# Re-timed software pipeline: earlier, more finely spread unit front stages and a longer-spaced expert (MoE) stage schedule

A Trainium2 kernel in raw Bass, reviewed for correctness before it was run.

## The reference

~~~python
import numpy as np
import jax
import jax.numpy as jnp
def _softmax(x, axis=-1):
    return jax.nn.softmax(x, axis=axis)
def _gelu(x):
    return jax.nn.gelu(x, approximate=True)
def _silu(x):
    return jax.nn.silu(x)
def _sigmoid(x):
    return jax.nn.sigmoid(x)
def _layernorm(x, axis=-1, eps=1e-05):
    m = jnp.mean(x, axis=axis, keepdims=True)
    v = jnp.var(x, axis=axis, keepdims=True)
    return (x - m) / jnp.sqrt(v + eps)
def _scatter_add(tgt, idx, src, axis=0):
    return tgt.at[idx].add(src)
def _segment_sum(src, seg, n):
    return jax.ops.segment_sum(src, seg, n)
kernel_name = 'mk_prb_d1_jaxref_r8_3e673c'
def setup_inputs(seed: int=0):
    np.random.seed(seed)
    _w = jnp.asarray
    def _L0_attn_setup():
        import jax, jax.numpy as jnp
        from jax import lax
        import numpy as np
        D_MODEL, D_STATE, D_CONV, EXPAND = (128, 16, 4, 2)
        D_INNER = EXPAND * D_MODEL
        DT_RANK = (D_MODEL + 15) // 16
        B, L = (2, 256)
        def layernorm(x, g, b, eps=1e-05):
            mu = jnp.mean(x, -1, keepdims=True)
            var = jnp.mean((x - mu) ** 2, -1, keepdims=True)
            return (x - mu) * lax.rsqrt(var + eps) * g + b
        def mamba(x, in_w, conv_w, conv_b, x_w, dt_w, dt_b, A_log, Dp, out_w):
            Bb, Ll, _ = x.shape
            xz = x @ in_w.T
            xi, z = jnp.split(xz, 2, axis=-1)
            xc = jnp.transpose(xi, (0, 2, 1))
            xc = lax.conv_general_dilated(xc, conv_w[:, None, :], (1,), [(D_CONV - 1, 0)], dimension_numbers=('NCH', 'OIH', 'NCH'), feature_group_count=D_INNER)
            xc = xc + conv_b[None, :, None]
            xi = jax.nn.silu(jnp.transpose(xc, (0, 2, 1)))
            dbc = xi @ x_w.T
            dt, Bm, Cm = jnp.split(dbc, [DT_RANK, DT_RANK + D_STATE], axis=-1)
            delta = jax.nn.softplus(dt @ dt_w.T + dt_b)
            A = -jnp.exp(A_log)
            def step(h, inp):
                d_t, B_t, C_t, u_t = inp
                dA = jnp.exp(d_t[..., None] * A)
                h = h * dA + (d_t * u_t)[..., None] * B_t[:, None, :]
                y = jnp.einsum('bdn,bn->bd', h, C_t)
                return (h, y)
            h0 = jnp.zeros((Bb, D_INNER, D_STATE), x.dtype)
            _, ys = lax.scan(step, h0, (jnp.swapaxes(delta, 0, 1), jnp.swapaxes(Bm, 0, 1), jnp.swapaxes(Cm, 0, 1), jnp.swapaxes(xi, 0, 1)))
            y = jnp.swapaxes(ys, 0, 1) + xi * Dp
            y = y * jax.nn.silu(z)
            return y @ out_w.T
        key = jax.random.key(seed)
        ks = jax.random.split(key, 20)
        s = lambda fan: 1.0 / np.sqrt(fan)
        def mamba_params(k):
            kk = jax.random.split(k, 8)
            return dict(in_w=jax.random.normal(kk[0], (2 * D_INNER, D_MODEL)) * s(D_MODEL), conv_w=jax.random.normal(kk[1], (D_INNER, D_CONV)) * s(D_CONV), conv_b=jnp.zeros((D_INNER,)), x_w=jax.random.normal(kk[2], (DT_RANK + 2 * D_STATE, D_INNER)) * s(D_INNER), dt_w=jax.random.normal(kk[3], (D_INNER, DT_RANK)) * s(DT_RANK), dt_b=jax.random.normal(kk[4], (D_INNER,)) * 0.1, A_log=jnp.log(jnp.arange(1, D_STATE + 1, dtype=jnp.float32))[None, :] * jnp.ones((D_INNER, 1)), D=jnp.ones((D_INNER,)), out_w=jax.random.normal(kk[5], (D_MODEL, D_INNER)) * s(D_INNER))
        f = mamba_params(ks[1])
        b = mamba_params(ks[2])
        inp = {'x': jax.random.normal(ks[0], (B, L, D_MODEL)), 'ln_g': jnp.ones((D_MODEL,)), 'ln_b': jnp.zeros((D_MODEL,)), 'combine_w': jax.random.normal(ks[3], (D_MODEL, 2 * D_MODEL)) * s(2 * D_MODEL), 'combine_b': jnp.zeros((D_MODEL,))}
        for name, p in (('f', f), ('b', b)):
            for k2, v in p.items():
                inp[f'{name}_{k2}'] = v
        return inp
    _L0_attn_in = _L0_attn_setup()
    def _L0_ffn_setup():
        import jax, jax.numpy as jnp
        import numpy as np
        S, B, H, I, E = (64, 2, 128, 352, 8)
        key = jax.random.key(seed)
        ks = jax.random.split(key, 5)
        return {'hidden_states': jax.random.normal(ks[0], (S, B, H), dtype=jnp.float32), 'router_w': jax.random.normal(ks[1], (E, H), dtype=jnp.float32) * 0.02, 'gate_w': jax.random.normal(ks[2], (E, I, H), dtype=jnp.float32) * 0.02, 'up_w': jax.random.normal(ks[3], (E, I, H), dtype=jnp.float32) * 0.02, 'down_w': jax.random.normal(ks[4], (E, H, I), dtype=jnp.float32) * 0.02}
    _L0_ffn_in = _L0_ffn_setup()
    _d = {'L0_attn_x': _L0_attn_in['x'], 'L0_attn_ln_g': _L0_attn_in['ln_g'], 'L0_attn_ln_b': _L0_attn_in['ln_b'], 'L0_attn_combine_w': _L0_attn_in['combine_w'], 'L0_attn_combine_b': _L0_attn_in['combine_b'], 'L0_attn_f_in_w': _L0_attn_in['f_in_w'], 'L0_attn_f_conv_w': _L0_attn_in['f_conv_w'], 'L0_attn_f_conv_b': _L0_attn_in['f_conv_b'], 'L0_attn_f_x_w': _L0_attn_in['f_x_w'], 'L0_attn_f_dt_w': _L0_attn_in['f_dt_w'], 'L0_attn_f_dt_b': _L0_attn_in['f_dt_b'], 'L0_attn_f_A_log': _L0_attn_in['f_A_log'], 'L0_attn_f_D': _L0_attn_in['f_D'], 'L0_attn_f_out_w': _L0_attn_in['f_out_w'], 'L0_attn_b_in_w': _L0_attn_in['b_in_w'], 'L0_attn_b_conv_w': _L0_attn_in['b_conv_w'], 'L0_attn_b_conv_b': _L0_attn_in['b_conv_b'], 'L0_attn_b_x_w': _L0_attn_in['b_x_w'], 'L0_attn_b_dt_w': _L0_attn_in['b_dt_w'], 'L0_attn_b_dt_b': _L0_attn_in['b_dt_b'], 'L0_attn_b_A_log': _L0_attn_in['b_A_log'], 'L0_attn_b_D': _L0_attn_in['b_D'], 'L0_attn_b_out_w': _L0_attn_in['b_out_w'], 'L0_ffn_router_w': _L0_ffn_in['router_w'], 'L0_ffn_gate_w': _L0_ffn_in['gate_w'], 'L0_ffn_up_w': _L0_ffn_in['up_w'], 'L0_ffn_down_w': _L0_ffn_in['down_w']}
    _x0 = _d['L0_attn_x']
    _d['L0_attn_x'] = jax.random.normal(jax.random.fold_in(jax.random.key(seed), 1), (8, 512, 128), dtype=_x0.dtype)
    del _x0
    return _d
def reference(L0_attn_x, L0_attn_ln_g, L0_attn_ln_b, L0_attn_combine_w, L0_attn_combine_b, L0_attn_f_in_w, L0_attn_f_conv_w, L0_attn_f_conv_b, L0_attn_f_x_w, L0_attn_f_dt_w, L0_attn_f_dt_b, L0_attn_f_A_log, L0_attn_f_D, L0_attn_f_out_w, L0_attn_b_in_w, L0_attn_b_conv_w, L0_attn_b_conv_b, L0_attn_b_x_w, L0_attn_b_dt_w, L0_attn_b_dt_b, L0_attn_b_A_log, L0_attn_b_D, L0_attn_b_out_w, L0_ffn_router_w, L0_ffn_gate_w, L0_ffn_up_w, L0_ffn_down_w):
    def _L0_attn_ref(x, ln_g, ln_b, combine_w, combine_b, f_in_w, f_conv_w, f_conv_b, f_x_w, f_dt_w, f_dt_b, f_A_log, f_D, f_out_w, b_in_w, b_conv_w, b_conv_b, b_x_w, b_dt_w, b_dt_b, b_A_log, b_D, b_out_w):
        import jax, jax.numpy as jnp
        from jax import lax
        import numpy as np
        D_MODEL, D_STATE, D_CONV, EXPAND = (128, 16, 4, 2)
        D_INNER = EXPAND * D_MODEL
        DT_RANK = (D_MODEL + 15) // 16
        B, L = (2, 256)
        def layernorm(x, g, b, eps=1e-05):
            mu = jnp.mean(x, -1, keepdims=True)
            var = jnp.mean((x - mu) ** 2, -1, keepdims=True)
            return (x - mu) * lax.rsqrt(var + eps) * g + b
        def mamba(x, in_w, conv_w, conv_b, x_w, dt_w, dt_b, A_log, Dp, out_w):
            Bb, Ll, _ = x.shape
            xz = x @ in_w.T
            xi, z = jnp.split(xz, 2, axis=-1)
            xc = jnp.transpose(xi, (0, 2, 1))
            xc = lax.conv_general_dilated(xc, conv_w[:, None, :], (1,), [(D_CONV - 1, 0)], dimension_numbers=('NCH', 'OIH', 'NCH'), feature_group_count=D_INNER)
            xc = xc + conv_b[None, :, None]
            xi = jax.nn.silu(jnp.transpose(xc, (0, 2, 1)))
            dbc = xi @ x_w.T
            dt, Bm, Cm = jnp.split(dbc, [DT_RANK, DT_RANK + D_STATE], axis=-1)
            delta = jax.nn.softplus(dt @ dt_w.T + dt_b)
            A = -jnp.exp(A_log)
            def step(h, inp):
                d_t, B_t, C_t, u_t = inp
                dA = jnp.exp(d_t[..., None] * A)
                h = h * dA + (d_t * u_t)[..., None] * B_t[:, None, :]
                y = jnp.einsum('bdn,bn->bd', h, C_t)
                return (h, y)
            h0 = jnp.zeros((Bb, D_INNER, D_STATE), x.dtype)
            _, ys = lax.scan(step, h0, (jnp.swapaxes(delta, 0, 1), jnp.swapaxes(Bm, 0, 1), jnp.swapaxes(Cm, 0, 1), jnp.swapaxes(xi, 0, 1)))
            y = jnp.swapaxes(ys, 0, 1) + xi * Dp
            y = y * jax.nn.silu(z)
            return y @ out_w.T
        residual = x
        xn = layernorm(x, ln_g, ln_b)
        out_f = mamba(xn, f_in_w, f_conv_w, f_conv_b, f_x_w, f_dt_w, f_dt_b, f_A_log, f_D, f_out_w)
        out_b = mamba(xn[:, ::-1], b_in_w, b_conv_w, b_conv_b, b_x_w, b_dt_w, b_dt_b, b_A_log, b_D, b_out_w)[:, ::-1]
        out = jnp.concatenate([out_f, out_b], axis=-1) @ combine_w.T + combine_b
        return out + residual
    def _L0_ffn_ref(hidden_states, router_w, gate_w, up_w, down_w):
        import jax, jax.numpy as jnp
        import numpy as np
        S, B, H, I, E = (64, 2, 128, 352, 8)
        router_logits = jnp.einsum('sbh,eh->sbe', hidden_states, router_w)
        routing_indices = jnp.argmax(router_logits, axis=-1)
        out = jnp.zeros_like(hidden_states)
        for e in range(E):
            mask = (routing_indices == e)[..., None]
            xe = jnp.where(mask, hidden_states, 0.0)
            g = jnp.einsum('sbh,ih->sbi', xe, gate_w[e])
            u = jnp.einsum('sbh,ih->sbi', xe, up_w[e])
            ye = jnp.einsum('sbi,hi->sbh', jax.nn.silu(g) * u, down_w[e])
            out = out + jnp.where(mask, ye, 0.0)
        return out
    x = L0_attn_x
    xn = _layernorm(x, axis=-1)
    x = x + _L0_attn_ref(xn, L0_attn_ln_g, L0_attn_ln_b, L0_attn_combine_w, L0_attn_combine_b, L0_attn_f_in_w, L0_attn_f_conv_w, L0_attn_f_conv_b, L0_attn_f_x_w, L0_attn_f_dt_w, L0_attn_f_dt_b, L0_attn_f_A_log, L0_attn_f_D, L0_attn_f_out_w, L0_attn_b_in_w, L0_attn_b_conv_w, L0_attn_b_conv_b, L0_attn_b_x_w, L0_attn_b_dt_w, L0_attn_b_dt_b, L0_attn_b_A_log, L0_attn_b_D, L0_attn_b_out_w) + _L0_ffn_ref(xn, L0_ffn_router_w, L0_ffn_gate_w, L0_ffn_up_w, L0_ffn_down_w)
    return x
_drawn_inputs = setup_inputs
def setup_inputs(seed=0):
    import zlib
    import numpy as np
    out = dict(_drawn_inputs(seed))
    spreads = {'L0_attn_ln_g': (1.0, 0.2),
     'L0_attn_ln_b': (0.0, 0.367),
     'L0_attn_combine_b': (0.0, 0.596),
     'L0_attn_f_conv_b': (0.0, 0.7),
     'L0_attn_f_D': (1.0, 0.573),
     'L0_attn_b_conv_b': (0.0, 0.688),
     'L0_attn_b_D': (1.0, 0.6)}
    factors = {'L0_attn_f_dt_b': 13.412,
     'L0_attn_b_dt_b': 13.769,
     'L0_ffn_router_w': 8.0,
     'L0_ffn_gate_w': 8.0,
     'L0_ffn_up_w': 8.0,
     'L0_ffn_down_w': 8.0,
     'L0_attn_f_A_log': 6.144,
     'L0_attn_b_A_log': 4.557}
    for name, (base, spread) in spreads.items():
        noise = np.random.default_rng([zlib.crc32(name.encode()), seed]).standard_normal(out[name].shape)
        drawn = base * np.exp(spread * noise) if base else spread * noise
        out[name] = jnp.asarray(drawn.astype(out[name].dtype))
    for name, factor in factors.items():
        out[name] = (out[name] * factor).astype(out[name].dtype)
    return out
~~~

## The kernel before

This version passed the check below.

~~~python
from contextlib import ExitStack
import concourse.bass as bass
from concourse import mybir
F32 = mybir.dt.float32
I32 = mybir.dt.int32
U32 = mybir.dt.uint32
ALU = mybir.AluOpType
ACT = mybir.ActivationFunctionType
AX_X = mybir.AxisListType.X
P = 128
NB, L, H = 8, 512, 128
KB = L // P
NBLK = NB * KB
DI, DS, DR, NTAP = 256, 16, 8, 4
NDBC = DR + 2 * DS
G, DD = 4, 32
R = DS // G
J = DI // DD
RH = 2
NSTEP = J * R // RH
UNITS = 2 * NB
E, IF, IFP = 8, 352, 384
NCH = IFP // P
NTILE = NBLK + E - 1
EPS = 1e-5
C_ID, C_TRI, C_SEL, C_IOTA, C_THR, C_NOTFIRST, C_TILE = 0, 128, 256, 288, 296, 328, 584
C_END = C_TILE + NTILE
class Flow:
    def __init__(self, sem):
        self.sem, self.value = sem, 0
class Queue:
    def __init__(self, own):
        self.ops, self.own, self.met = [], own, {}
    def wait(self, *marks):
        for mark in marks:
            if mark is None:
                continue
            flow, value = mark
            if self.met.get(id(flow), 0) >= value:
                continue
            self.met[id(flow)] = value
            self.ops.append(lambda e, s=flow.sem, v=value: e.wait_ge(s, v))
    def run(self, fn, signal=True, flow=None, by=1):
        if not signal:
            self.ops.append(fn)
            return None
        flow = flow or self.own
        flow.value += by
        self.ops.append(lambda e: fn(e).then_inc(flow.sem, by))
        return flow, flow.value
    def play(self, e):
        for op in self.ops:
            op(e)
def mamba_moe_kernel(nc, x, in_wT, conv_wT, conv_b, x_wT, dt_wT, dt_b, A_log, Dp, out_w, comb_wT, comb_b,
                     ln_g, ln_b, router_wT, gate_up, down, consts, out):
    ctx = ExitStack()
    with ctx:
        def sb(name, shape, dt=F32):
            return ctx.enter_context(nc.sbuf_tensor(name, shape, dt))
        def flow(name):
            return Flow(ctx.enter_context(nc.semaphore(name)))
        def dram(name, shape, dt=F32):
            return nc.dram_tensor(name, shape, dt, kind="Internal").ap()
        xn_d = dram("xn_scratch", (NBLK * P, H))
        xn2_d = dram("xn2_scratch", (NBLK * P, H))
        base_d = dram("base_scratch", (NBLK * P, H))
        attn_d = dram("attn_scratch", (NBLK * P, H))
        sorted_d = dram("sorted_tokens", (NTILE * P, H))
        ffn_d = dram("sorted_ffn", (NTILE * P, H))
        delta_d = dram("delta_scratch", (2, DD, J, L))
        du_d = dram("du_scratch", (2, DD, J, L))
        dbc_d = dram("dbc_scratch", (2, NDBC, L))
        def by_batch(t, b):
            return t.rearrange("(b k p) h -> b p k h", b=NB, p=P)[b]
        cst = sb("cst", [P, C_END])
        ones = sb("ones", [P, P])
        neg_half = sb("neg_half", [P, KB])
        w_in = sb("w_in", [P, 2, NTAP + 1, DI])
        w_x = sb("w_x", [P, 2, 2, NDBC])
        w_dt = sb("w_dt", [DR, 2, DI])
        diag_D = sb("diag_D", [P, 2, 2, P])
        w_out = sb("w_out", [P, 2, 2, H])
        cols = sb("cols", [P, 16])
        A_sb = sb("A_sb", [P, 2, J, R])
        rw = sb("rw", [P, E])
        comb_bias = sb("comb_bias", [P, H])
        xt = sb("xt", [P, KB, H])
        xn = sb("xn", [P, KB, H])
        xn2 = sb("xn2", [P, KB, H])
        stats = sb("stats", [P, KB, 6])
        moments = sb("moments", [P, KB, 2])
        rstd = sb("rstd", [P, KB])
        rstd2 = sb("rstd2", [P, KB])
        xnT = sb("xnT", [P, L])
        xn2_in = sb("xn2_in", [P, KB, H])
        xpad = sb("xpad", [P, 2, L + 6])
        xi = sb("xi", [P, 2, 2, L])
        tmpA = sb("tmpA", [P, 2, L])
        tmpB = sb("tmpB", [P, 2, L])
        du = tmpB
        zs = sb("zs", [P, 2, 2, L])
        dbc = sb("dbc", [NDBC, L])
        NP = 4
        delta_rep = sb("delta_rep", [P, NP, 2, L])
        du_rep = sb("du_rep", [P, NP, 2, L])
        B_rep = sb("B_rep", [P, 2, R, L])
        C_rep = sb("C_rep", [P, 2, R, L])
        NA, NH, LEAD = 4, 6, 3
        dA = sb("dA", [P, NA, RH * L + 1])
        hs = sb("hs", [P, NH, RH * L])
        yg = sb("yg", [P, 2, 2, L])
        base_in = sb("base_in", [P, KB, H])
        NW = 3
        gu_w = sb("gu_w", [P, NW, 2, IFP])
        dn_w = sb("dn_w", [P, NW, NCH, H])
        xs = sb("xs", [P, 2, H])
        xsT = sb("xsT", [P, 2, P])
        th_f = sb("th_f", [P, 2, IFP])
        act_f = sb("act_f", [P, 2, IFP])
        ys = sb("ys", [P, 2, H])
        fin = (xt, xn)
        attn_in = sb("attn_in", [P, 2, KB, H])
        logits = sb("logits", [P, NBLK, E])
        pos_u = sb("pos_u", [P, NBLK], U32)
        ej_i = sb("ej_i", [P, NTILE], I32)
        small = sb("small", [P, 64])
        def bank(name):
            return ctx.enter_context(nc.psum_tensor(name, [P, 512], F32))
        Y = [bank("y0"), bank("y1")]
        FB = [bank("front0"), bank("front1")]
        MB = bank("mixed")
        GB, UB, TB = bank("gate"), bank("up"), bank("turn")
        pe, act, dve, pool, sp = (Queue(flow("done_" + n)) for n in ("pe", "act", "dve", "pool", "sp"))
        fl = {}
        def dma(dst, src, name, k=0, q=None):
            key = f"dma_{name}{k}"
            if key not in fl:
                fl[key] = flow(key)
            return (q or sp).run(lambda e: e.dma_start(dst, src), flow=fl[key], by=16)
        t = {}
        ident = cst[:, C_ID:C_ID + P]
        tri = cst[:, C_TRI:C_TRI + P]
        sel = cst[:, C_SEL:C_SEL + DD]
        t["cst"] = dma(cst[:, :], consts, "w")
        cwb = delta_rep[:, :, :, :].rearrange("p a b c -> p (a b c)")[:, 0:2 * NTAP * DI].rearrange(
            "p (d k c) -> p d k c", d=2, k=NTAP)
        inw_t = du_rep[:, :, :, :].rearrange("p a b c -> p (a b c)")[:, 0:2 * 2 * DI].rearrange(
            "p (d c) -> p d c", d=2)
        outw_t = hs[:, 0, 0:2 * DI].rearrange("p (d c) -> p d c", d=2)
        combw_t = hs[:, 1, 0:2 * H].rearrange("p (d o) -> p d o", d=2)
        for d in range(2):
            dma(cwb[:, d, :, :], conv_wT[d].rearrange("k c -> (k c)").unsqueeze(0).broadcast_to([P, NTAP * DI]), "w")
            dma(inw_t[:, d, :], in_wT[d], "w")
            dma(w_x[:, d, :, :], x_wT[d], "w")
            dma(w_dt[:, d, :], dt_wT[d], "w")
            dma(cols[:, 2 * d:2 * d + 2], conv_b[d], "w")
            dma(cols[:, 4 + 2 * d:6 + 2 * d], dt_b[d], "w")
            dma(cols[:, 8 + 2 * d:10 + 2 * d], Dp[d], "w")
            dma(A_sb[:, d, :, :], A_log[d], "w")
            dma(outw_t[:, d, :], out_w[d], "w")
            dma(combw_t[:, d, :], comb_wT[:, d, :], "w")
        dma(cols[:, 12:13], ln_g, "w")
        dma(cols[:, 13:14], ln_b, "w")
        dma(rw[:, :], router_wT, "w")
        weights_in = dma(comb_bias[:, :], comb_b.broadcast_to([P, H]), "w")
        def conv_bias(d, h):
            return cols[:, 2 * d + h:2 * d + h + 1]
        def dt_bias(d, h):
            return cols[:, 4 + 2 * d + h:5 + 2 * d + h]
        t["ones"] = dve.run(lambda e: e.memset(ones[:, :], 1.0))
        t["pow"] = dve.run(lambda e: e.memset(neg_half[:, :], -0.5))
        t["xpad0"] = dve.run(lambda e: e.memset(xpad[:, :, :], 0.0))
        t["dA0"] = dve.run(lambda e: e.memset(dA[:, :, :], 0.0))
        t["sorted0"] = dve.run(lambda e: e.memset(act_f[:, :, :], 0.0))
        dve.wait(weights_in)
        for d in range(2):
            t["w_in"] = dve.run(lambda e, d=d: e.scalar_tensor_tensor(
                w_in[:, d, 0:NTAP, :], inw_t[:, d, 0:DI].unsqueeze(1).broadcast_to([P, NTAP, DI]), 0.5,
                cwb[:, d, :, :], ALU.mult, ALU.mult))
            t["w_in"] = dve.run(lambda e, d=d: e.tensor_scalar(
                w_in[:, d, NTAP, :], inw_t[:, d, DI:2 * DI], 0.5, None, ALU.mult))
            for h in range(2):
                t["diag"] = dve.run(lambda e, d=d, h=h: e.tensor_scalar(
                    diag_D[:, d, h, :], ident, cols[:, 8 + 2 * d + h:9 + 2 * d + h], None, ALU.mult))
        t["conv_bias"] = dve.run(lambda e: e.tensor_scalar(cols[:, 0:4], cols[:, 0:4], 0.5, None, ALU.mult))
        act.wait(weights_in)
        a1 = act.run(lambda e: e.activation(A_sb[:, :, :, :], A_sb[:, :, :, :], ACT.Exp))
        dve.wait(a1)
        t["A"] = dve.run(lambda e: e.tensor_scalar(A_sb[:, :, :, :], A_sb[:, :, :, :], -1.0, None, ALU.mult))
        pe.wait(weights_in)
        for d in range(2):
            for h in range(2):
                m = pe.run(lambda e, d=d, h=h: e.matmul(
                    MB[:, (2 * d + h) * H:(2 * d + h + 1) * H], outw_t[:, d, h * P:(h + 1) * P],
                    combw_t[:, d, :], start=True, stop=True))
        dve.wait(m)
        t["w_out"] = dve.run(lambda e: e.tensor_copy(
            w_out[:, :, :, :].rearrange("p d h o -> p (d h o)"), MB[:, :]))
        t["MB free"] = t["w_out"]
        t["staging"] = t["w_out"]
        def moments_of(src, mark, r):
            dve.wait(mark)
            for k in range(KB):
                s = dve.run(lambda e, k=k: e.bn_stats(stats[:, k, :], src[:, k, :]))
            dve.wait(s)
            for k in range(KB):
                m = dve.run(lambda e, k=k: e.bn_aggr(moments[:, k, :], stats[:, k, :]))
            pool.wait(m, t["pow"])
            v = pool.run(lambda e: e.tensor_scalar(r[:, :], moments[:, :, 1], EPS, None, ALU.add))
            pool.wait(v)
            return pool.run(lambda e: e.tensor_tensor(r[:, :], r[:, :], neg_half[:, :], ALU.pow))
        def normalize(dst, src, r):
            for k in range(KB):
                m = dve.run(lambda e, k=k: e.tensor_scalar(
                    dst[:, k, :], src[:, k, :], moments[:, k, 0:1], r[:, k:k + 1], ALU.subtract, ALU.mult))
            return m
        def ln_load(c):
            sp.wait(t.get("xt free"))
            t["xt"] = dma(xt[:, :, :], by_batch(x, c), "xt")
        def ln_first(c):
            t["rstd"] = moments_of(xt, t["xt"], rstd)
        def ln_second(c):
            dve.wait(t["rstd"], t.get("xn stored"), t.get("xn read"))
            t["xn"] = normalize(xn, xt, rstd)
            t["rstd2"] = moments_of(xn, t["xn"], rstd2)
            pool.wait(t["xn"], weights_in)
            b1 = pool.run(lambda e: e.tensor_tensor(xt[:, :, :], xt[:, :, :], xn[:, :, :], ALU.add))
            pool.wait(b1)
            t["base"] = pool.run(lambda e: e.tensor_tensor(
                xt[:, :, :], xt[:, :, :], comb_bias[:, :].unsqueeze(1).broadcast_to([P, KB, H]), ALU.add))
            sp.wait(t["xn"])
            t["xn stored"] = dma(by_batch(xn_d, c), xn[:, :, :], "xnout")
            sp.wait(t["base"])
            t["xt free"] = dma(by_batch(base_d, c), xt[:, :, :], "baseout")
            t["base stored", c] = t["xt free"]
            pe.wait(t["xn"], t["cst"], t.get("TB free"))
            for k in range(KB):
                m = pe.run(lambda e, k=k: e.transpose(TB[:, k * P:(k + 1) * P], xn[:, k, :], ident))
            t["xn read"] = m
            act.wait(m, t.get("logits mm"))
            t["xnT"] = act.run(lambda e: e.copy(xnT[:, :], TB[:, :]))
        def ln_third(c):
            dve.wait(t["rstd2"], t.get("xn2 stored"))
            m = normalize(xn2, xn, rstd2)
            t["xn read"] = m
            sp.wait(m)
            t["xn2 stored"] = dma(by_batch(xn2_d, c), xn2[:, :, :], "xn2out")
            t["xn2 in dram", c] = t["xn2 stored"]
            pe.wait(t["xnT"])
            for k in range(KB):
                m = pe.run(lambda e, k=k: e.matmul(TB[:, k * E:(k + 1) * E], xnT[:, k * P:(k + 1) * P], rw[:, :],
                                                   start=True, stop=True))
            t["logits mm"] = m
            act.wait(m)
            t["TB free"] = act.run(lambda e: e.copy(
                logits[:, c * KB:(c + 1) * KB, :].rearrange("p k e -> p (k e)"), TB[:, 0:KB * E]))
            t["logits"] = t["TB free"]
        def batch_load(b):
            sp.wait(t["xn2 in dram", b], t.get("xn2_in free"))
            t["xn2_in"] = dma(xn2_in[:, :, :], by_batch(xn2_d, b), "xn2in")
        def batch_turn(b):
            pe.wait(t["xn2_in"], t["cst"], t.get(("FB free", 0)))
            for k in range(KB):
                m = pe.run(lambda e, k=k: e.transpose(FB[0][:, k * P:(k + 1) * P], xn2_in[:, k, :], ident))
            t["xn2_in free"] = m
            act.wait(m, t["xpad0"], weights_in, t.get(("in proj", 2 * b - 3)))
            t["xpad", b] = act.run(lambda e: e.activation(
                xpad[:, b % 2, 3:3 + L], FB[0][:, :], ACT.Identity, scale=cols[:, 12:13], bias=cols[:, 13:14]))
            t["FB free", 0] = t["xpad", b]
        def in_proj(v, h):
            b, d = divmod(v, 2)
            pe.wait(t["xpad", b], t["w_in"], t.get(("FB free", 1 - h)))
            for k in range(NTAP):
                at = k if d == 0 else 2 * (NTAP - 1) - k
                m = pe.run(lambda e, k=k, at=at: e.matmul(
                    FB[1 - h][:, :], w_in[:, d, k, h * P:(h + 1) * P], xpad[:, b % 2, at:at + L],
                    start=(k == 0), stop=(k == NTAP - 1)), signal=k == NTAP - 1)
            t["in", v, h] = m
        def z_proj(v, h):
            b, d = divmod(v, 2)
            pe.wait(t["FB free", 1 - h])
            t["z", v, h] = pe.run(lambda e: e.matmul(
                FB[1 - h][:, :], w_in[:, d, NTAP, h * P:(h + 1) * P], xpad[:, b % 2, 3:3 + L],
                start=True, stop=True))
            t["in proj", v] = t["z", v, h]
        def xi_act(v, h):
            act.wait(t["in", v, h], t["conv_bias"], t.get(("delta stored", v - 1)), t.get(("du made", v - 1)))
            act.run(lambda e: e.activation(tmpA[:, h, :], FB[1 - h][:, :], ACT.Identity,
                                           bias=conv_bias(v % 2, h)), signal=False)
            t["th", v, h] = act.run(lambda e: e.activation(tmpB[:, h, :], FB[1 - h][:, :], ACT.Tanh,
                                                           bias=conv_bias(v % 2, h)))
            t["FB free", 1 - h] = t["th", v, h]
        def xi_mul(v, h):
            dve.wait(t["th", v, h], t.get(("D mm", v - 2)), t.get(("du made", v - 1)))
            t["xi", v, h] = dve.run(lambda e: e.scalar_tensor_tensor(
                xi[:, v % 2, h, :], tmpB[:, h, :], 1.0, tmpA[:, h, :], ALU.add, ALU.mult))
        def z_act(v, h):
            act.wait(t["z", v, h], t["xi", v, h])
            t["thz", v, h] = act.run(lambda e: e.activation(tmpB[:, h, :], FB[1 - h][:, :], ACT.Tanh))
        def z_mul(v, h):
            dve.wait(t["thz", v, h])
            t["zs", v, h] = dve.run(lambda e: e.scalar_tensor_tensor(
                zs[:, v % 2, h, :], tmpB[:, h, :], 1.0, FB[1 - h][:, :], ALU.add, ALU.mult))
            t["FB free", 1 - h] = t["zs", v, h]
        def x_proj(v):
            d = v % 2
            pe.wait(t["xi", v, 0], t["xi", v, 1], weights_in, t["MB free"])
            for h in range(2):
                m = pe.run(lambda e, h=h: e.matmul(MB[0:NDBC, :], w_x[:, d, h, :], xi[:, v % 2, h, :],
                                                   start=(h == 0), stop=(h == 1)), signal=h == 1)
            t["dbc mm"] = m
        def dbc_out(v):
            act.wait(t["dbc mm"], t.get("dbc stored"), t.get(("dt", v - 1, 1)))
            t["dbc"] = act.run(lambda e: e.copy(dbc[:, :], MB[0:NDBC, :]))
            t["MB free"] = t["dbc"]
            sp.wait(t["dbc"], t.get(("BC", v - 2)))
            t["dbc stored"] = dma(dbc_d[v % 2], dbc[:, :], "dbcout")
        def dt_proj(v):
            d = v % 2
            pe.wait(t["dbc"])
            for h in range(2):
                pe.wait(t["FB free", 1 - h])
                t["dt", v, h] = pe.run(lambda e, h=h: e.matmul(
                    FB[1 - h][:, :], w_dt[:, d, h * P:(h + 1) * P], dbc[0:DR, :], start=True, stop=True))
        def softplus_max(v):
            for h in range(2):
                dve.wait(t["dt", v, h], t["xi", v, h])
                t["m", v, h] = dve.run(lambda e, h=h: e.tensor_scalar(
                    tmpA[:, h, :], FB[1 - h][:, :], dt_bias(v % 2, h), 0.0, ALU.add, ALU.max))
        def softplus_log(v):
            for h in range(2):
                act.wait(t["m", v, h], t["zs", v, h])
                m = act.run(lambda e, h=h: e.activation(tmpB[:, h, :], FB[1 - h][:, :], ACT.Abs,
                                                        bias=dt_bias(v % 2, h)))
                t["FB free", 1 - h] = m
            act.wait(m)
            m = act.run(lambda e: e.activation(tmpB[:, :, :], tmpB[:, :, :], ACT.Exp, scale=-1.0))
            act.wait(m)
            t["log", v] = act.run(lambda e: e.activation(tmpB[:, :, :], tmpB[:, :, :], ACT.Ln, bias=1.0))
        def BC_load(v):
            k = v % 2
            sp.wait(t["dbc stored"], t.get(("mult", v - 2, NSTEP - 1)), t.get(("C mult", v - 2, NSTEP - 1)))
            for dst, row in ((B_rep, DR), (C_rep, DR + DS)):
                t["BC", v] = dma(dst[:, k, :, :].rearrange("p r t -> p (r t)"),
                                 dbc_d[k, row:row + DS, :].rearrange("(g r) t -> g (r t)", g=G)
                                 .unsqueeze(1).broadcast_to([G, DD, R * L]), "bc", k)
        def delta_out(v):
            k = v % 2
            pool.wait(t["log", v])
            t["delta", v] = pool.run(lambda e: e.tensor_tensor(tmpA[:, :, :], tmpA[:, :, :], tmpB[:, :, :],
                                                               ALU.add))
            pool.wait(t["delta", v], t["xi", v, 0], t["xi", v, 1], t.get(("du stored", v - 1)))
            t["du made", v] = pool.run(lambda e: e.tensor_tensor(du[:, :, :], tmpA[:, :, :], xi[:, k, :, :],
                                                                 ALU.mult))
            sp.wait(t["delta", v], t.get(("pair", 4 * (v - 2) + 3)))
            for h in range(2):
                t["delta stored", v] = dma(
                    delta_d[k].rearrange("e j t -> j e t")[4 * h:4 * h + 4], tmpA[:, h, :], "dout")
            sp.wait(t["du made", v])
            for h in range(2):
                t["du stored", v] = dma(
                    du_d[k].rearrange("e j t -> j e t")[4 * h:4 * h + 4], du[:, h, :], "dout")
            t["delta stored", v] = t["du stored", v]
        def pair_load(v, p):
            k, q = v % 2, 4 * v + p
            sp.wait(t["du stored", v], t.get(("pair used", q - NP)), t["staging"], t["w_in"])
            for dst, src in ((delta_rep, delta_d), (du_rep, du_d)):
                t["pair", q] = dma(dst[:, q % NP, :, :].rearrange("p j t -> p (j t)"),
                                   src[k, :, 2 * p:2 * p + 2, :].rearrange("e j t -> e (j t)")
                                   .unsqueeze(0).broadcast_to([G, DD, 2 * L]), "pair", q % NP)
        def place(s):
            return s // 4, (s // 2) % 2, s % 2
        def decay(u, s):
            p, rh, jj = place(s)
            m, q, d = NSTEP * u + s, 4 * u + p, u % 2
            act.wait(t["pair", q], t["A"], t["dA0"], t.get(("scan", m - NA)))
            src = delta_rep[:, q % NP, jj, 1:L] if d == 0 else delta_rep[:, q % NP, jj, 0:L - 1]
            for r in range(RH):
                i = act.run(lambda e, r=r: e.activation(
                    dA[:, m % NA, r * L + 1:(r + 1) * L], src, ACT.Exp,
                    scale=A_sb[:, d, 2 * p + jj, RH * rh + r:RH * rh + r + 1]), signal=r == RH - 1)
            t["decay", m] = i
        def du_B(u, s):
            p, rh, jj = place(s)
            m, q = NSTEP * u + s, 4 * u + p
            dve.wait(t["pair", q], t["BC", u], t.get(("y mm", m - NH)), t["staging"])
            t["mult", m] = dve.run(lambda e: e.tensor_tensor(
                hs[:, m % NH, :].rearrange("p (r t) -> p r t", r=RH),
                du_rep[:, q % NP, jj, :].unsqueeze(1).broadcast_to([P, RH, L]),
                B_rep[:, u % 2, RH * rh:RH * rh + RH, :], ALU.mult))
            t["mult", u, s] = t["mult", m]
            t["du read", q] = t["mult", m]
        def scan(u, s):
            m, d, n = NSTEP * u + s, u % 2, RH * L
            dve.wait(t["mult", m], t["decay", m])
            a = dA[:, m % NA, 0:n] if d == 0 else dA[:, m % NA, 1:n + 1][:, ::-1]
            b = hs[:, m % NH, :] if d == 0 else hs[:, m % NH, :][:, ::-1]
            t["scan", m] = dve.run(lambda e: e.tensor_tensor_scan(b, a, b, 0.0, ALU.mult, ALU.add))
            t["pair used", 4 * u + s // 4] = t["scan", m]
        def times_C(u, s):
            p, rh, jj = place(s)
            m = NSTEP * u + s
            pool.wait(t["scan", m], t["BC", u])
            t["C mult", m] = pool.run(lambda e: e.tensor_tensor(
                hs[:, m % NH, :], hs[:, m % NH, :],
                C_rep[:, u % 2, RH * rh:RH * rh + RH, :].rearrange("p r t -> p (r t)"), ALU.mult))
            t["C mult", u, s] = t["C mult", m]
        def skip_mm(u, h):
            i = 2 * u + h
            pe.wait(t["xi", u, h], t["diag"], t.get(("gated", i - 2)))
            t["D mm", u] = pe.run(lambda e: e.matmul(Y[i % 2][:, :], diag_D[:, u % 2, h, :], xi[:, u % 2, h, :],
                                                     start=True, stop=False, skip_group_check=True))
        def sum_states(u, s):
            p, rh, jj = place(s)
            m, h = NSTEP * u + s, (2 * p) // 4
            pe.wait(t["C mult", m - 1], t["C mult", m])
            for r in range(RH):
                for w in range(2):
                    c = (2 * p + w) % 4
                    i = pe.run(lambda e, r=r, w=w, c=c: e.matmul(
                        Y[h][c * DD:(c + 1) * DD, :], sel, hs[:, (m - 1 + w) % NH, r * L:(r + 1) * L],
                        start=False, stop=(rh == 1 and r == RH - 1), skip_group_check=True),
                        signal=(r == RH - 1 and w == 1))
            t["y mm", m] = t["y mm", m - 1] = i
        def gate(u, h):
            m = NSTEP * u + 8 * h + 7
            dve.wait(t["y mm", m], t["zs", u, h], t.get(("out mm", u // 2 - 1)))
            t["gated", 2 * u + h] = dve.run(lambda e: e.tensor_tensor(
                yg[:, u % 2, h, :], Y[h][:, :], zs[:, u % 2, h, :], ALU.mult))
        def base_load(b):
            sp.wait(t["base stored", b], t.get("attn stored"))
            t["base in"] = dma(base_in[:, :, :], by_batch(base_d, b), "basein")
        def out_mm(b):
            pe.wait(t["gated", 4 * b + 1], t["gated", 4 * b + 3], t["w_out"], t["MB free"])
            for k in range(KB):
                for i in range(4):
                    m = pe.run(lambda e, k=k, i=i: e.matmul(
                        MB[:, k * H:(k + 1) * H], yg[:, i // 2, i % 2, k * P:(k + 1) * P],
                        w_out[:, i // 2, i % 2, :], start=(i == 0), stop=(i == 3)), signal=(k == KB - 1 and i == 3))
            t["out mm", b] = m
        def out_add(b):
            dve.wait(t["out mm", b], t["base in"])
            m = dve.run(lambda e: e.tensor_tensor(base_in[:, :, :].rearrange("p k h -> p (k h)"), MB[:, :],
                                                  base_in[:, :, :].rearrange("p k h -> p (k h)"), ALU.add))
            t["MB free"] = m
            sp.wait(m)
            t["attn stored"] = t["attn stored", b] = dma(by_batch(attn_d, b), base_in[:, :, :], "attnout")
        def scratch(i, n=NBLK * E):
            return gu_w[:, i // 3, :, :].rearrange("p a b -> p (a b)")[:, (i % 3) * 256:(i % 3) * 256 + n]
        def clear_sorted():
            sp.wait(t["sorted0"])
            flat = sorted_d.rearrange("(n p) h -> p n h", p=P)
            for n in range(0, NTILE, KB):
                w = min(KB, NTILE - n)
                t["sorted clear"] = dma(flat[:, n:n + w, :],
                                         act_f[:, :, :].rearrange("p a c -> p (a c)")[:, 0:w * H].rearrange(
                                             "p (n h) -> p n h", h=H), "clear")
        def route():
            one, val, pref, cnt, cum, tmp = (scratch(i) for i in range(6))
            ke = "p (k e) -> p k e"
            iota = cst[:, C_IOTA:C_IOTA + E].unsqueeze(1).broadcast_to([P, NBLK, E])
            best, low = small[:, 0:32], small[:, 32:64]
            def step(fn, *marks):
                dve.wait(*marks)
                m = dve.run(fn)
                dve.wait(m)
                return m
            step(lambda e: e.tensor_reduce(best, logits[:, :, :], AX_X, ALU.max), t["logits"], t["cst"])
            step(lambda e: e.tensor_tensor(val.rearrange(ke, e=E), logits[:, :, :],
                                           best.unsqueeze(2).broadcast_to([P, NBLK, E]), ALU.is_ge))
            step(lambda e: e.scalar_tensor_tensor(val.rearrange(ke, e=E), val.rearrange(ke, e=E), -float(E), iota,
                                                  ALU.mult, ALU.add))
            step(lambda e: e.tensor_reduce(low, val.rearrange(ke, e=E), AX_X, ALU.min))
            m = step(lambda e: e.tensor_tensor(one.rearrange("p (e k) -> p k e", e=E), val.rearrange(ke, e=E),
                                               low.unsqueeze(2).broadcast_to([P, NBLK, E]), ALU.is_equal))
            pe.wait(m, t["ones"], t["TB free"])
            pe.run(lambda e: e.matmul(TB[:, 0:256], tri, one, start=True, stop=True), signal=False)
            m = pe.run(lambda e: e.matmul(TB[:, 256:512], ones[:, :], one, start=True, stop=True))
            step(lambda e: e.tensor_copy(cnt, TB[:, 256:512]), m)
            t["TB free"] = step(lambda e: e.tensor_copy(pref, TB[:, 0:256]))
            step(lambda e: e.tensor_tensor_scan(cum, cst[:, C_NOTFIRST:C_NOTFIRST + 256], cnt, 0.0,
                                                ALU.mult, ALU.add))
            step(lambda e: e.tensor_tensor(pref, pref, cum, ALU.add))
            step(lambda e: e.tensor_tensor(pref, pref, cnt, ALU.subtract))
            total = cum.rearrange("p (e k) -> p e k", e=E)[:, :, NBLK - 1:NBLK].broadcast_to([P, E, NBLK])
            thr = cst[:, C_THR:C_THR + NBLK].unsqueeze(1).broadcast_to([P, E, NBLK])
            step(lambda e: e.tensor_tensor(tmp.rearrange("p (e k) -> p e k", e=E), total, thr, ALU.is_gt))
            ntile, end, first = small[:, 0:E], small[:, E:2 * E], small[:, 2 * E:3 * E]
            step(lambda e: e.tensor_reduce(ntile, tmp.rearrange("p (e k) -> p e k", e=E), AX_X, ALU.add))
            step(lambda e: e.tensor_tensor_scan(end, ones[:, 0:E], ntile, 0.0, ALU.mult, ALU.add), t["ones"])
            step(lambda e: e.tensor_tensor(first, end, ntile, ALU.subtract))
            step(lambda e: e.scalar_tensor_tensor(
                pref.rearrange("p (e k) -> p e k", e=E), first.unsqueeze(2).broadcast_to([P, E, NBLK]), float(P),
                pref.rearrange("p (e k) -> p e k", e=E), ALU.mult, ALU.add))
            step(lambda e: e.tensor_tensor(pref, pref, one, ALU.mult))
            step(lambda e: e.tensor_reduce(low, pref.rearrange("p (e k) -> p k e", e=E), AX_X, ALU.add))
            t["pos"] = step(lambda e: e.tensor_copy(pos_u[:, :], low))
            te = scratch(6, NTILE * E)
            step(lambda e: e.tensor_tensor(
                te.rearrange("p (n e) -> p n e", e=E), end.unsqueeze(1).broadcast_to([P, NTILE, E]),
                cst[:, C_TILE:C_TILE + NTILE].unsqueeze(2).broadcast_to([P, NTILE, E]), ALU.is_le))
            step(lambda e: e.tensor_reduce(tmp[:, 0:NTILE], te.rearrange("p (n e) -> p n e", e=E), AX_X, ALU.add))
            t["tile expert"] = step(lambda e: e.tensor_scalar(ej_i[:, :], tmp[:, 0:NTILE], float(E - 1), None,
                                                              ALU.min))
        def scatter(c):
            sp.wait(t["xn stored"], t.get(("scattered", c - 2)))
            src = attn_in[:, c % 2, :, :]
            got = dma(src, by_batch(xn_d, c), "regather", c % 2)
            pool.wait(got, t["pos"], t["sorted clear"])
            for k in range(KB):
                if ("scatter", c % 2) not in fl:
                    fl["scatter", c % 2] = flow(f"dma_scatter{c % 2}")
                t["scattered", c] = pool.run(lambda e, k=k: e.indirect_dma_start(
                    out=sorted_d, out_offset=bass.IndirectOffsetOnAxis(
                        ap=pos_u[:, c * KB + k:c * KB + k + 1], axis=0),
                    in_=src[:, k, :], in_offset=None), flow=fl["scatter", c % 2], by=16)
        def expert_load(n):
            w = n % NW
            sp.wait(t["scattered", NB - 2], t["scattered", NB - 1], t["tile expert"], t.get(("down mm", n - NW)),
                    t.get(("turn xs", n - 2)))
            t["xs", n] = dma(xs[:, n % 2, :], sorted_d[n * P:(n + 1) * P, :], "xs", n % 2)
            def load(e, dst, src):
                ex = e.value_load(ej_i[0:1, n:n + 1], min_val=0, max_val=E - 1)
                return e.dma_start(dst, src[bass.ds(ex, 1)].rearrange("a p c -> p (a c)"))
            for dst, src in ((gu_w[:, w, :, :].rearrange("p a c -> p (a c)"), gate_up),
                             (dn_w[:, w, :, :].rearrange("p a c -> p (a c)"), down)):
                key = f"dma_experts{w}"
                if key not in fl:
                    fl[key] = flow(key)
                t["weights", n] = sp.run(lambda e, dst=dst, src=src: load(e, dst, src), flow=fl[key], by=16)
        def expert_turn(n):
            pe.wait(t["xs", n], t["TB free"])
            t["turn xs", n] = pe.run(lambda e: e.transpose(TB[:, 0:P], xs[:, n % 2, :], ident))
            act.wait(t["turn xs", n], t.get(("up mm", n - 2)))
            t["xsT", n] = act.run(lambda e: e.copy(xsT[:, n % 2, :], TB[:, 0:P]))
            t["TB free"] = t["xsT", n]
        def expert_up(n):
            w = n % NW
            pe.wait(t["xsT", n], t["weights", n], t.get(("acted", n - 1)))
            for a, dst in ((0, GB), (1, UB)):
                for c in range(NCH):
                    m = pe.run(lambda e, a=a, c=c, dst=dst: e.matmul(
                        dst[:, c * P:(c + 1) * P], gu_w[:, w, a, c * P:(c + 1) * P], xsT[:, n % 2, :],
                        start=True, stop=True), signal=c == NCH - 1)
                if a == 0:
                    t["gate mm", n] = m
            t["up mm", n] = m
        def expert_tanh(n):
            act.wait(t["gate mm", n], t.get(("acted", n - 2)))
            t["th_f", n] = act.run(lambda e: e.activation(th_f[:, n % 2, :], GB[:, 0:IFP], ACT.Tanh, scale=0.5))
        def expert_act(n):
            dve.wait(t["th_f", n], t.get(("down mm", n - 2)), t["sorted clear"])
            m = dve.run(lambda e: e.scalar_tensor_tensor(th_f[:, n % 2, :], th_f[:, n % 2, :], 1.0, GB[:, 0:IFP],
                                                         ALU.add, ALU.mult))
            dve.wait(m, t["up mm", n])
            t["acted", n] = dve.run(lambda e: e.scalar_tensor_tensor(
                act_f[:, n % 2, :], th_f[:, n % 2, :], 0.5, UB[:, 0:IFP], ALU.mult, ALU.mult))
        def expert_down(n):
            w = n % NW
            pe.wait(t["acted", n], t["TB free"])
            for c in range(NCH):
                m = pe.run(lambda e, c=c: e.matmul(TB[:, 0:H], act_f[:, n % 2, c * P:(c + 1) * P], dn_w[:, w, c, :],
                                                   start=(c == 0), stop=(c == NCH - 1)), signal=c == NCH - 1)
            t["down mm", n] = m
        def expert_out(n):
            act.wait(t["down mm", n], t.get(("ys stored", n - 2)))
            t["TB free"] = act.run(lambda e: e.copy(ys[:, n % 2, :], TB[:, 0:H]))
            sp.wait(t["TB free"])
            t["ys stored", n] = dma(ffn_d[n * P:(n + 1) * P, :], ys[:, n % 2, :], "ysout", n % 2)
        def gather(b):
            k2 = b % 2
            pool.wait(t["ys stored", NTILE - 2], t["ys stored", NTILE - 1], t.get(("out stored", b - 2)),
                      t["xt free"], t["xn stored"], t["xn read"])
            if ("gather", k2) not in fl:
                fl["gather", k2] = flow(f"dma_gather{k2}")
            for k in range(KB):
                t["gathered", b] = pool.run(lambda e, k=k: e.indirect_dma_start(
                    out=fin[k2][:, k, :], out_offset=None, in_=ffn_d,
                    in_offset=bass.IndirectOffsetOnAxis(ap=pos_u[:, b * KB + k:b * KB + k + 1], axis=0)),
                    flow=fl["gather", k2], by=16)
        def final_load(b):
            k2 = b % 2
            sp.wait(t["attn stored", b], t.get(("out stored", b - 2)), t["scattered", NB - 2 + k2])
            t["attn in", b] = dma(attn_in[:, k2, :, :], by_batch(attn_d, b), "attnin", k2)
        def final(b):
            k2 = b % 2
            dve.wait(t["attn in", b], t["gathered", b])
            m = dve.run(lambda e: e.tensor_tensor(fin[k2][:, :, :], fin[k2][:, :, :], attn_in[:, k2, :, :], ALU.add))
            sp.wait(m)
            t["out stored", b] = dma(by_batch(out, b), fin[k2][:, :, :], "out", k2)
        later = {}
        def at(step, fn, *a):
            later.setdefault(step, []).append((fn, a))
        def front(v, s0=None):
            plan = [(0, batch_turn, v // 2)] if v % 2 == 0 else []
            plan += [(1, in_proj, v, 0), (1, in_proj, v, 1), (2, xi_act, v, 0), (2, xi_act, v, 1),
                     (3, xi_mul, v, 0), (3, xi_mul, v, 1), (3, z_proj, v, 0), (3, z_proj, v, 1),
                     (4, z_act, v, 0), (4, z_act, v, 1), (5, z_mul, v, 0), (5, z_mul, v, 1), (4, x_proj, v),
                     (5, dbc_out, v), (6, dt_proj, v), (7, softplus_max, v), (7, softplus_log, v),
                     (7, BC_load, v), (9, delta_out, v), (11, pair_load, v, 0), (13, pair_load, v, 1)]
            for k, fn, *a in sorted(plan, key=lambda x: x[0]):
                if s0 is None:
                    fn(*a)
                else:
                    at(s0 + k, fn, *a)
        ln_load(0)
        ln_first(0)
        ln_second(0)
        ln_third(0)
        batch_load(0)
        front(0)
        clear_sorted()
        for u in range(UNITS):
            s0 = NSTEP * u
            at(s0, pair_load, u, 2)
            at(s0 + 4, pair_load, u, 3)
            if u + 1 < UNITS:
                front(u + 1, s0)
                if u % 2 == 0 and u + 2 < UNITS:
                    at(s0 + 12, batch_load, (u + 2) // 2)
            at(s0 + 10, gate, u, 0)
            at(s0 + NSTEP + 2, gate, u, 1)
            if u % 2 == 1:
                at(s0 + NSTEP - 2, base_load, u // 2)
                at(s0 + NSTEP + 7, out_mm, u // 2)
                at(s0 + NSTEP + 9, out_add, u // 2)
        for c in range(1, NB):
            s0 = 8 * (c - 1)
            at(s0, ln_load, c)
            at(s0 + 2, ln_first, c)
            at(s0 + 4, ln_second, c)
            at(s0 + 7, ln_third, c)
        r0 = 8 * (NB - 1) + 2
        at(r0, route)
        for c in range(NB):
            at(r0 + 2 + 2 * c, scatter, c)
        f0, gap = r0 + 24, 3
        for n in range(NTILE):
            s0 = f0 + gap * n
            for k, fn in ((0, expert_load), (3, expert_turn), (4, expert_up), (5, expert_tanh), (6, expert_act),
                          (7, expert_down), (8, expert_out)):
                at(s0 + k, fn, n)
        g0 = f0 + gap * NTILE + 10
        last = UNITS * NSTEP
        for b in range(NB):
            s0 = max(g0 + 4 * b, NSTEP * (2 * b + 2) + 9)
            at(s0, gather, b)
            at(s0, final_load, b)
            at(s0 + 3, final, b)
        for m in range(LEAD):
            decay(0, m)
        du_B(0, 0)
        m = 0
        while m < last or any(k >= m for k in later):
            if m + LEAD < last:
                decay(*divmod(m + LEAD, NSTEP))
            for fn, a in later.get(m, ()):
                fn(*a)
            if m < last:
                u, s = divmod(m, NSTEP)
                if s % 8 == 0:
                    skip_mm(u, s // 8)
                if m + 1 < last:
                    du_B(*divmod(m + 1, NSTEP))
                scan(u, s)
                times_C(u, s)
                if s % 2:
                    sum_states(u, s)
            m += 1
        for name, f in list(fl.items()):
            sp.wait((f, f.value))
        block = ctx.enter_context(nc.Block())
        @block.sync
        def _(e):
            sp.play(e)
        @block.tensor
        def _(e):
            pe.play(e)
        @block.scalar
        def _(e):
            act.play(e)
        @block.vector
        def _(e):
            dve.play(e)
        @block.gpsimd
        def _(e):
            pool.play(e)
def shape_constants():
    import numpy as np
    c = np.zeros((P, C_END), np.float32)
    c[:, C_ID:C_ID + P] = np.eye(P)
    c[:, C_TRI:C_TRI + P] = np.triu(np.ones((P, P)), 1)
    c[:, C_SEL:C_SEL + DD] = np.tile(np.eye(DD), (G, 1))
    c[:, C_IOTA:C_IOTA + E] = np.arange(E)
    c[:, C_THR:C_THR + NBLK] = P * np.arange(NBLK)
    c[:, C_NOTFIRST:C_NOTFIRST + E * NBLK] = np.tile(np.arange(NBLK) > 0, E)
    c[:, C_TILE:C_TILE + NTILE] = np.arange(NTILE)
    return c
def kernel(**inputs):
    import numpy as np
    import concourse.bacc as bacc
    from concourse.bass_utils import run_bass_kernel_spmd
    a = {k: np.asarray(v) for k, v in inputs.items()}
    def both(name, lay):
        return np.ascontiguousarray(np.stack([lay(a[f"L0_attn_{d}_{name}"]) for d in "fb"]))
    def halves(v):
        return v.reshape(2, P).T
    gate_up = np.zeros((E, P, 2, IFP), np.float32)
    gate_up[:, :, 0, :IF] = a["L0_ffn_gate_w"].transpose(0, 2, 1)
    gate_up[:, :, 1, :IF] = a["L0_ffn_up_w"].transpose(0, 2, 1)
    down = np.zeros((E, IFP, H), np.float32)
    down[:, :IF] = a["L0_ffn_down_w"].transpose(0, 2, 1)
    arrays = {
        "x": a["L0_attn_x"].reshape(NBLK * P, H),
        "in_wT": both("in_w", lambda w: w.T),
        "conv_wT": both("conv_w", lambda w: w.T),
        "conv_b": both("conv_b", halves),
        "x_wT": both("x_w", lambda w: w.T.reshape(2, P, NDBC).transpose(1, 0, 2)),
        "dt_wT": both("dt_w", lambda w: w.T),
        "dt_b": both("dt_b", halves),
        "A_log": both("A_log", lambda w: w.reshape(J, DD, G, R).transpose(2, 1, 0, 3).reshape(P, J, R)),
        "Dp": both("D", halves),
        "out_w": both("out_w", lambda w: w),
        "comb_wT": a["L0_attn_combine_w"].T.reshape(2, P, H).transpose(1, 0, 2),
        "comb_b": a["L0_attn_combine_b"].reshape(1, H),
        "ln_g": a["L0_attn_ln_g"].reshape(P, 1),
        "ln_b": a["L0_attn_ln_b"].reshape(P, 1),
        "router_wT": a["L0_ffn_router_w"].T,
        "gate_up": gate_up.reshape(E, P, 2 * IFP),
        "down": down.reshape(E, NCH, P, H).transpose(0, 2, 1, 3).reshape(E, P, NCH * H),
        "consts": shape_constants(),
    }
    nc = bacc.Bacc("TRN2", target_bir_lowering=False, num_devices=1)
    fed, args = {}, []
    for name, v in arrays.items():
        v = np.ascontiguousarray(v)
        fed["in_" + name] = v
        args.append(nc.dram_tensor("in_" + name, v.shape, mybir.dt.from_np(v.dtype), kind="ExternalInput").ap())
    out = nc.dram_tensor("out_0", (NBLK * P, H), F32, kind="ExternalOutput").ap()
    mamba_moe_kernel(nc, *args, out)
    r = run_bass_kernel_spmd(nc, [fed], core_ids=[0])
    return r.results[0]["out_0"].reshape(NB, L, H)
~~~

## The change

The change gives each engine more slack between dependent stages that are interleaved with the scan loop. The front of the next Mamba unit (transpose, input projection, gating, dt path) starts up to five steps earlier and is spread over more steps, with `batch_load` moved up to match. In the expert pipeline, the PSUM-to-SBUF copy of the transposed tokens becomes its own stage, `expert_xT`. The up, tanh, act, down and out stages are spaced further apart so that PE, ACT and DVE wait less on each other.

~~~diff
--- before.py
+++ after.py
@@ -530,8 +530,9 @@
                 t["weights", n] = sp.run(lambda e, dst=dst, src=src: load(e, dst, src), flow=fl[key], by=16)
         def expert_turn(n):
             pe.wait(t["xs", n], t["TB free"])
             t["turn xs", n] = pe.run(lambda e: e.transpose(TB[:, 0:P], xs[:, n % 2, :], ident))
+        def expert_xT(n):
             act.wait(t["turn xs", n], t.get(("up mm", n - 2)))
             t["xsT", n] = act.run(lambda e: e.copy(xsT[:, n % 2, :], TB[:, 0:P]))
             t["TB free"] = t["xsT", n]
         def expert_up(n):
@@ -591,19 +592,19 @@
         later = {}
         def at(step, fn, *a):
             later.setdefault(step, []).append((fn, a))
         def front(v, s0=None):
-            plan = [(0, batch_turn, v // 2)] if v % 2 == 0 else []
-            plan += [(1, in_proj, v, 0), (1, in_proj, v, 1), (2, xi_act, v, 0), (2, xi_act, v, 1),
-                     (3, xi_mul, v, 0), (3, xi_mul, v, 1), (3, z_proj, v, 0), (3, z_proj, v, 1),
-                     (4, z_act, v, 0), (4, z_act, v, 1), (5, z_mul, v, 0), (5, z_mul, v, 1), (4, x_proj, v),
-                     (5, dbc_out, v), (6, dt_proj, v), (7, softplus_max, v), (7, softplus_log, v),
-                     (7, BC_load, v), (9, delta_out, v), (11, pair_load, v, 0), (13, pair_load, v, 1)]
+            plan = [(-5, batch_turn, v // 2)] if v % 2 == 0 else []
+            plan += [(-4, in_proj, v, 0), (-3, in_proj, v, 1), (-2, xi_act, v, 0), (-1, xi_act, v, 1),
+                     (0, z_proj, v, 0), (1, xi_mul, v, 0), (1, xi_mul, v, 1), (1, z_proj, v, 1),
+                     (2, z_act, v, 0), (3, z_act, v, 1), (2, x_proj, v), (4, z_mul, v, 0), (4, z_mul, v, 1),
+                     (4, dbc_out, v), (5, dt_proj, v), (5, BC_load, v), (6, softplus_max, v),
+                     (7, softplus_log, v), (8, delta_out, v), (10, pair_load, v, 0), (12, pair_load, v, 1)]
             for k, fn, *a in sorted(plan, key=lambda x: x[0]):
                 if s0 is None:
                     fn(*a)
                 else:
-                    at(s0 + k, fn, *a)
+                    at(max(0, s0 + k), fn, *a)
         ln_load(0)
         ln_first(0)
         ln_second(0)
         ln_third(0)
@@ -616,9 +617,9 @@
             at(s0 + 4, pair_load, u, 3)
             if u + 1 < UNITS:
                 front(u + 1, s0)
                 if u % 2 == 0 and u + 2 < UNITS:
-                    at(s0 + 12, batch_load, (u + 2) // 2)
+                    at(s0 + 9, batch_load, (u + 2) // 2)
             at(s0 + 10, gate, u, 0)
             at(s0 + NSTEP + 2, gate, u, 1)
             if u % 2 == 1:
                 at(s0 + NSTEP - 2, base_load, u // 2)
@@ -636,12 +637,12 @@
             at(r0 + 2 + 2 * c, scatter, c)
         f0, gap = r0 + 24, 3
         for n in range(NTILE):
             s0 = f0 + gap * n
-            for k, fn in ((0, expert_load), (3, expert_turn), (4, expert_up), (5, expert_tanh), (6, expert_act),
-                          (7, expert_down), (8, expert_out)):
+            for k, fn in ((0, expert_load), (3, expert_turn), (4, expert_xT), (5, expert_up), (6, expert_tanh),
+                          (8, expert_act), (9, expert_down), (11, expert_out)):
                 at(s0 + k, fn, n)
-        g0 = f0 + gap * NTILE + 10
+        g0 = f0 + gap * NTILE + 12
         last = UNITS * NSTEP
         for b in range(NB):
             s0 = max(g0 + 4 * b, NSTEP * (2 * b + 2) + 9)
             at(s0, gather, b)
~~~

## The check

The check is the build for the chip, then a run in the instruction-level simulator with its race detector on. The run must end, and the outputs must be finite and agree with the reference within bounds. The ways it can end:

A. it passes
B. a data race: two accesses to the same memory (SBUF, PSUM or DRAM) that nothing orders, a PSUM bank conflict among them
C. a semaphore race: a wait that different increments can meet, or an increment or clear that is not ordered with a wait and can change what the wait sees
D. deadlock or hang: instructions wait on each other for ever, whether the build finds the cycle, the simulator stops, or the run times out
E. NaN or inf turns up in an output or on the way
F. wrong values: finite, but they differ from the reference by more than the check allows
G. a read of memory that was never written or still holds another tile's data, or an access out of bounds
H. the build refuses the kernel: no space, an operand or instruction that the hardware rules do not allow, or a check of the builder such as low-precision accumulation
I. the chip stops the program with an error

## The review, before the run

**Deadlock and missing marks.** Every wait uses a mark already recorded in `t`, so the record order is itself a legal execution and no cycle can form. The direct lookups in the moved code all resolve:
- `batch_load(b)` at 16u+9 follows `ln_third` (step 7 for b=1) and precedes `batch_turn` at 16u+11.
- `z_proj` at 0/1 follows `xi_act` at -2/-1.
- `dt_proj` at 5 follows `z_mul` at 4.
- `pair_load(v,0)` at +10 precedes `decay(v,0)` at +13.
- For v=1 the clamped stages all land in step 0, in sorted order.

**Front banks.** `softplus_log(v-1)` frees FB at 16(v-2)+7. The next `batch_turn` and `in_proj` come at +11 and +12. Safe.

**tmpA/tmpB.** `xi_act(v)` comes at 16(v-2)+14 and 15, after `delta_out(v-1)` at +8. It waits on `("delta stored", v - 1)` and `("du made", v - 1)`. Safe.

**xi, zs, xpad.**
- `xi_mul(v)` waits on `("D mm", v - 2)`, recorded at 16(v-2)+8.
- `gate(v-2,1)` now falls between `xi_mul` (+1) and `z_mul` (+4). Both are on DVE, and the scan at +3 waits on a DVE mark later than the gate.
- xpad reuse waits on `("in proj", 2 * b - 3)`, which is still the last z matmul.

**MB, dbc, B_rep/C_rep.** `x_proj` is at +2, `dbc_out` at +4, `out_mm` at +7 and `out_add` at +9, so MB users do not interleave. `BC_load` at +5 follows the last `C mult` of v-2 at -1. Safe.

**Expert SBUF buffers and gate/up banks.** Expert n starts at f0+3n.
- `expert_load(n)` needs `down mm` n-3, recorded in the same step. Insertion is by ascending n, so down comes first.
- `expert_up(n)` needs `acted` n-1, also in the same step and also recorded first.
- xs, xsT, th_f, act_f and ys all wait on their n-2 users. Safe.

**TB bank: the least trusted place.** Both `expert_turn` (`TB[:, 0:P]`) and `expert_down` (`TB[:, 0:H]`) write the same 128 columns. In the expert stages only the ACT copies update `t["TB free"]`; neither PE write claims the bank. The scheme therefore works only if each PE write is followed by its own copy before another PE write is recorded.

The old offsets kept that. Turn and its copy shared one step, and down/out sat in the next two residues modulo 3.

With the new offsets:
- `expert_down(n)` is at f0+3n+9.
- `expert_turn(n+2)` is at f0+3(n+2)+3 = f0+3n+9, the same step, recorded after down.
- `expert_xT(n+2)` is at f0+3n+10.
- `expert_out(n)` is at f0+3n+11.

When `expert_turn(n+2)` runs `pe.wait(t["xs", n], t["TB free"])`, the mark is still the copy made by `expert_out(n-1)`. `expert_down(n)` has already waited for that copy, so nothing holds the transpose back. PE writes the down product and then overwrites it with the transpose of tile n+2.

ACT next copies xsT(n+2), correctly. `expert_out(n)` then copies `TB[:, 0:H]` into `ys`, and what it copies is that same transpose. Its wait on `down mm` n is dropped as already met, because ACT has waited for the later PE value.

This hits n = 0..36. Only tiles 37 and 38 have no later turn and keep their result. 4096 tokens need at least 32 tiles, so nearly every token gets transposed normalised inputs in place of its FFN output.

**Would the race detector report it?** The two PE writes are in PE program order, as with the unsynchronised `skip_mm` and `sum_states` writes into Y. The transpose reaches `expert_out(n)` through `turn xs`, the ACT wait in `expert_xT`, then ACT program order. The next `expert_down` waits for `expert_out(n)`. All accesses are ordered, so the wrong data is deterministic. The Trainium skill's PSUM page says PE writes land in issue order, which fits a silent overwrite.

**Numerics.** The copied values are finite, so no NaN appears. FFN weights have spread about 0.16, so FFN outputs are of order several. Replacing them cannot stay within any sensible bound.

Chances: A 2%, B 7%, C 1%, D 1%, E 1%, F 86%, G 1%, H 1%, I 0%.

Forecast: F.

## The result

The version gave wrong values.

~~~text
output 0 (8, 512, 128): relative error 9.082e-01 (under 2e-2 is asked for); farthest at (0, 130, 14): 1.880645751953125 for 38.952796936035156
~~~

## The repair

A later version passed the same check. Against the failing version:

~~~diff
--- before.py
+++ after.py
@@ -639,9 +639,9 @@
         for n in range(NTILE):
             s0 = f0 + gap * n
             for k, fn in ((0, expert_load), (3, expert_turn), (4, expert_xT), (5, expert_up), (6, expert_tanh),
-                          (8, expert_act), (9, expert_down), (11, expert_out)):
+                          (7, expert_act), (8, expert_down), (9, expert_out)):
                 at(s0 + k, fn, n)
-        g0 = f0 + gap * NTILE + 12
+        g0 = f0 + gap * NTILE + 10
         last = UNITS * NSTEP
         for b in range(NB):
             s0 = max(g0 + 4 * b, NSTEP * (2 * b + 2) + 9)
~~~

## Why

The fault is the offset list of the expert stages, `(8, expert_act), (9, expert_down), (11, expert_out)`, together with the way the bank `TB` is handed over.

Both `expert_turn` (`TB[:, 0:P]`) and `expert_down` (`TB[:, 0:H]`) write the same 128 columns. In the expert stages the mark `t["TB free"]` is set only by the ACT copies, in `expert_xT` and `expert_out`. A PE write does not claim the bank, so a second PE write recorded before the copy of the first finds the old mark and goes ahead.

Count the steps, with `gap = 3`, from f0 + 3n:

- `expert_xT(n+1)` is at +7 and `expert_out(n-1)` at +8.
- `expert_down(n)` is at +9.
- `expert_turn(n+2)` is at 3·2 + 3 = +9. It is recorded after `expert_down(n)`, because experts are inserted in ascending n.
- `expert_xT(n+2)` is at +10 and `expert_out(n)` at +11.

At +9 both PE stages wait on the same mark. That mark is the copy by `expert_out(n-1)`, or for n = 0 the copy by `expert_xT(1)`. The transpose of tile n+2 therefore overwrites the down product of tile n before anyone reads it. `expert_xT(n+2)` copies the transpose, rightly, and `expert_out(n)` then copies it again into `ys`.

Its wait on `t["down mm", n]` is no protection. ACT has already waited for the later PE count of `turn xs` n+2, so `Queue.wait` drops it.

NTILE is 39, so tiles 0 to 36 each have a later turn and lose their result. Their rows of `ffn_d` hold the transpose of tile n+2 (normalised tokens and zero padding) instead of the FFN output. This fits the message: a relative error of 9.082e-01, and an element worth 38.95 in the reference that came out as 1.88, as if a large FFN term were missing. Everything is ordered, so the race detector has nothing to report.

In the repair, `expert_down` moves to +8 and `expert_out` to +9. The order becomes `expert_xT(n+1)` at +7, `expert_down(n)` at +8, then at +9 `expert_out(n)` followed by `expert_turn(n+2)`. The out stage comes first in that step because n is inserted before n+2. Each turn and each down now has its copy recorded before the next of them writes `TB`, and the transpose waits for `expert_out(n)`. This is a cure, since the data now survives until it is read.

The move of `expert_out` decides. With `expert_down` at 8 and `expert_out` left at 11, the turn at +9 would still come between them. By the same count, `expert_out` at 9 alone should be enough, with down at 9 just before it (not run).

Moving `expert_act` from 8 to 7 is not needed for this fault. Putting `g0` back to 10 only moves the gathers and final stages of batches 0 to 6 two steps earlier; both values lie after the last `expert_out`.

The `expert_xT` split, the new `front` offsets and the earlier `batch_load` all stay in the passing version, so they did no harm by themselves.

The repair does not make the protocol itself safe: `t["TB free"]` still relies on the schedule. The output shown gives only an overall error and the worst element, so it does not show which tiles were wrong; that comes from the count.

## On a chip

A chip should lose the same tiles with no error (not run): the semaphore waits let the transpose follow the down product and make both ACT copies come after it. This rests on the code and on the skill's PSUM page, which says that PE writes land in issue order.

## The review in hindsight

The forecast was right and named the cause. The deciding step was listing the offsets of every writer and reader of `TB`. It found `expert_down(n)` and `expert_turn(n+2)` both at f0+3n+9, with `expert_out(n)` only at f0+3n+11. The review also noted that in these stages `t["TB free"]` is set only by ACT copies, and that `expert_out`'s own wait is already met. Asking why all accesses are nevertheless ordered separated F from B.

One small slip: it says that at `expert_turn(n+2)` the mark "is still the copy made by `expert_out(n-1)`". For n = 0 there is no such copy, and the mark is the one from `expert_xT(1)`. The conclusion is unchanged.

## What to carry to other kernels

When stage offsets of a software pipeline change, reduce each offset by the gap and list, for every shared bank, the order of all its writers and readers across neighbouring trips. A "free" mark that is set only by the reader does not hold back a second write of the same bytes that is recorded before the read of the first. Here both writes were on PE and the waits ordered the reads after them, so nothing raced and this run showed the lost value only as a mismatch with the reference.
